# A change to a kernel

A Trainium2 kernel in Tile for eight cores. Each change is traced through the code before it is run; then its result is given, and at the end why.

## The inputs

From the reference program:

~~~python
kernel_name = 'mk_conv_preact_d1_conv_nchw256_e9570a'
_drawn_inputs = setup_float32
def setup_float32(seed: int = 0):
    np.random.seed(seed)
    _w = jnp.asarray
    def _rec_inputs():
        import jax
        import jax.numpy as jnp
        _gk = jax.random.key(0)
        x = -7.109e-05 + 0.9999 * jax.random.normal(jax.random.fold_in(_gk, 1), (16, 256, 128, 128), jnp.float32)
        return x
    x = _rec_inputs()
    def _L0_conv_setup():
        import jax, jax.numpy as jnp
        import numpy as np
        POS_IDX = np.array([0, 2, 4, 10, 14, 20, 22, 24])
        NEG_IDX = np.array([6, 7, 8, 11, 13, 16, 17, 18])
        def _build_rpdc_kernel(weight):
            C = weight.shape[0]
            w = weight.reshape(C, 1, 9)
            tap = w[:, :, 1:]
            buf = jnp.zeros((C, 1, 25), dtype=weight.dtype)
            buf = buf.at[:, :, POS_IDX].set(tap)
            buf = buf.at[:, :, NEG_IDX].set(-tap)
            return buf.reshape(C, 1, 5, 5)
        key = jax.random.key(0)
        kx, kw = jax.random.split(key)
        x = jax.random.normal(kx, (16, 256, 128, 128), dtype=jnp.float32)
        weight = jax.random.normal(kw, (256, 1, 3, 3), dtype=jnp.float32) * 0.1
        return {'x': x, 'weight': weight}
    _L0_conv_all = _L0_conv_setup()
    _L0_conv_in = {k: v for k, v in _L0_conv_all.items() if k in ('weight', )}
    del _L0_conv_all
    return {
        "x": x,
        "L0_conv_weight": _L0_conv_in["weight"],
    }
def setup_float32(seed=0):
    import zlib
    import numpy as np
    out = dict(_drawn_inputs(seed))
    spreads = {}
    factors = {}
    for name, (base, spread) in spreads.items():
        noise = np.random.default_rng([zlib.crc32(name.encode()), seed]).standard_normal(out[name].shape)
        drawn = base * np.exp(spread * noise) if base else spread * noise
        out[name] = jnp.asarray(drawn.astype(out[name].dtype))
    for name, factor in factors.items():
        out[name] = (out[name] * factor).astype(out[name].dtype)
    return out
def setup_inputs():
    return {k: jnp.asarray(v).astype(jnp.bfloat16) for k, v in setup_float32(0).items()}
~~~

## The kernel

This version passes the check below.

~~~python
import ml_dtypes
import numpy as np
import concourse.bass as bass
from concourse import mybir
from concourse.libnrt import ArmIdentity, get_dma_mask_from_physical, logical_to_physical_core_id
BF16 = mybir.dt.bfloat16
F32 = mybir.dt.float32
ALU = mybir.AluOpType
ACTF = mybir.ActivationFunctionType
N_CORES = 8
PHASES = 4
EXTRA0 = 29
OWN0 = 28
RANKS = ((4, 1, 5), (2, 6, 3, 7))
FIRST = (4, 0)
DEPTH = (5, 3)
NX = 8
EARLY = 4
NM = 11
PITCH = 66
BAND = NM * PITCH
SLOTS = [
    (None, None, 0, (4, 6, 1)),
    (None, None, 3, (5,)),
    (1, 0, 1, (6, 1)),
    (1, 0, 2, (7, 2)),
    (1, 0, 3, (8, 3)),
    (None, None, 2, (2, 7)),
    (0, 1, 1, (1, 6)),
    (0, 1, 2, (2, 7)),
    (0, 1, 3, (3, 8)),
    (None, None, 1, (4,)),
    (None, None, 4, (5, 8, 3)),
]
POS_IDX = [0, 2, 4, 10, 14, 20, 22, 24]
NEG_IDX = [6, 7, 8, 11, 13, 16, 17, 18]
TERM = {(1, i // 5 - 2, i % 5): t + 1 for t, i in enumerate(POS_IDX)}
TERM.update({(-1, i // 5 - 2, i % 5): t + 1 for t, i in enumerate(NEG_IDX)})
def _band_runs():
    left = set()
    for m, (ain, aout, dxi, taps) in enumerate(SLOTS):
        for t in taps:
            hits = [(sg, s) for s in (0, -1, 1) for sg in (1, -1)
                    if TERM.get((sg, 2 * s + (0 if ain is None else ain - aout), dxi)) == t]
            assert len(hits) == 1
            left.add((hits[0][0], m * PITCH + 1 - hits[0][1], t))
    assert len(left) == 22
    runs = []
    while left:
        best = None
        for a in sorted(left):
            for b in sorted(left):
                if b[0] == a[0] and b[1] > a[1] and b[2] > a[2]:
                    run, dc, dt = [a, b], b[1] - a[1], b[2] - a[2]
                    while (a[0], run[-1][1] + dc, run[-1][2] + dt) in left:
                        run.append((a[0], run[-1][1] + dc, run[-1][2] + dt))
                    if best is None or len(run) > len(best):
                        best = run
        best = best or [min(left)]
        two = len(best) > 1
        runs.append((best[0][0], best[0][1], best[1][1] - best[0][1] if two else 1,
                     best[0][2], best[1][2] - best[0][2] if two else 1, len(best)))
        left -= set(best)
    return runs
def input_shard_spec():
    return {}
def _credit_signals(ranks):
    table = [()] * 128
    for base in range(0, 128, 8):
        core = [logical_to_physical_core_id(base + r) for r in range(8)]
        table[core[0]] = tuple((core[r], r + 3 if r < 5 else r + 7) for r in ranks)
    return tuple(table)
CREDITS = tuple(_credit_signals(sorted(ranks)) for ranks in RANKS)
def _identity():
    return np.tile(np.eye(64, dtype=np.float32), (2, 1)).astype(ml_dtypes.bfloat16)
def kernel(tc, ins, outs):
    nc = tc.nc
    x, wt, out = ins["x"], ins["L0_conv_weight"], outs[0]
    xv = x.rearrange("b (g q c) (h a) w -> g b (c h) q (a w)", q=4, c=2, a=2)
    ov = out.rearrange("b c (h a) w -> b h c (a w)", a=2)
    from contextlib import ExitStack
    with ExitStack() as es:
        pool = lambda name, bufs, **kw: es.enter_context(tc.tile_pool(name=name, bufs=bufs, **kw))
        const = pool("const", 1)
        rpool = pool("recv", 1)
        wpool = pool("wpool", 2)
        wxpool = pool("wxpool", 1)
        xpool = pool("xpool", 1)
        npool = pool("npool", 1)
        spool = pool("spool", 3)
        small = pool("small", 4)
        dpool = pool("dpool", PHASES, space=bass.MemoryType.DRAM)
        pconv = pool("pconv", 3, space=bass.MemoryType.PSUM)
        pstat = pool("pstat", 1, space=bass.MemoryType.PSUM)
        wrev = const.tile([128, 4 * BAND], BF16, name="wrev")
        ident_d = nc.inline_tensor(_identity(), name="identity")
        ident = const.tile([128, 64], BF16, name="ident")
        wraw = const.tile([2, 32, 4, 9], BF16, name="wraw")
        def group_index(eng):
            pid = eng.partition_id()
            idx = (2 * pid + 3) % 7
            return pid, idx, idx + (OWN0 - 3) * (pid == 0)
        nc.scalar.dma_start(out=wraw[:].rearrange("c g q t -> c (g q) t"), in_=wt.rearrange("(j c) o kh kw -> c j (o kh kw)", c=2))
        nc.scalar.dma_start(out=ident[:], in_=ident_d[:, :])
        psp, isp, g0sp = group_index(nc.sync)
        eps = const.tile([128, 1], F32, name="eps")
        nc.vector.memset(eps[:], 1e-5)
        ones = const.tile([128, 128], F32, name="ones")
        nc.vector.memset(ones[:], 1.0 / 128.0)
        zeros = const.tile([128, 512], BF16, name="zeros")
        nc.vector.memset(zeros[:], 0.0)
        bands = [const.tile([2, 62 + 4 * BAND + 2], BF16, name=f"band{i}") for i in range(2)]
        nc.vector.memset(bands[0][:], 0.0)
        pdv, idv, g0dv = group_index(nc.vector)
        recv = [[rpool.tile([128, len(RANKS[t]), 2048], BF16, name=f"recv{t}_{d}") for d in range(DEPTH[t])] for t in range(2)]
        xbuf = [xpool.tile([128, 2, 4, 256], BF16, name=f"xt{i}") for i in range(NX)]
        xn = []
        for i in range(2):
            t = npool.tile([128, 4, 2, 2, 132], BF16, name=f"xn{i}")
            nc.gpsimd.memset(t[:, :, :, :, 0:2], 0.0)
            nc.gpsimd.memset(t[:, :, :, :, 130:132], 0.0)
            xn.append(t)
        steps = []
        for ph in range(PHASES):
            for i in range(8):
                steps.append((ph, i))
                if ph and i % 3 == 1 and sum(j == PHASES for j, _ in steps) < 8:
                    steps.append((PHASES, sum(j == PHASES for j, _ in steps)))
        assert len(steps) == 40 and all(j == 0 for j, _ in steps[:NX])
        def load(k, images=(0, 1), when=None):
            j, i = steps[k]
            xt = xbuf[k % NX]
            for b in images:
                if j == PHASES:
                    src, cond = xv[bass.ds(isp + (EXTRA0 - FIRST[0]), 1), 2 * i + b], has_extra
                elif j == 0:
                    src, cond = xv[bass.ds(g0sp, 1), 2 * i + b], when
                else:
                    src, cond = xv[bass.ds(isp + 7 * j, 1), 2 * i + b], not0
                src = src.rearrange("o p q e -> (o p) q e")
                for q in ((slice(0, 2), slice(2, 4)) if (k, b) == (0, 0) else (slice(0, 4),)):
                    for e in ((slice(0, 256),) if k < NX else (slice(0, 128), slice(128, 256))):
                        nc.sync.dma_start(out=xt[:, b, q, e], in_=src[:, q, e], cond=cond)
        load(0)
        is0 = nc.sync.snap(psp == 0)
        not0 = nc.sync.snap(psp > 0)
        has_extra = nc.sync.snap(isp >= FIRST[0])
        warm = const.tile([128, 1], F32, name="warm")
        nc.scalar.activation(out=warm[:], in_=eps[:], func=ACTF.Sqrt)
        runs = _band_runs()
        width = 62 + 4 * BAND + 2
        def fill_band(j, reverse=False):
            g = g0dv if j == 0 else idv + (7 * j if j < PHASES else EXTRA0 - FIRST[0])
            for sg, col, dc, tap, dt, n in runs:
                band = bands[int(reverse)][:]
                at, step = 62 + col, 1
                if reverse:
                    at, step = width - 1 - at, -1
                dst = bass.AP(tensor=band.tensor, offset=band.offset + at,
                              ap=[list(band.ap[0]), [2 * BAND * step, 2], [BAND * step, 2], [dc * step, n]])
                src = wraw[:, bass.ds(g, 1)].rearrange("c g (l p) t -> c p (g l) t", l=2)[:, :, :, tap:tap + (n - 1) * dt + 1:dt]
                nc.vector.tensor_scalar(out=dst, in0=src, scalar1=float(sg), scalar2=None, op0=ALU.mult)
        def weight_tile(j):
            return (wxpool.tile([128, 4, NM, PITCH], BF16, name="wx") if j == PHASES else
                    wpool.tile([128, 4, NM, PITCH], BF16, name="wm"))
        def spread_band(wtile, p):
            n = 2 * BAND
            for c in range(2):
                row = bands[0][c:c + 1, 0:n]
                src = bass.AP(tensor=row.tensor, offset=row.offset + 63 + p * n, ap=[list(row.ap[0]), [-1, 64], [1, n]])
                nc.sync.dma_start(out=wtile[64 * c:64 * c + 64, 2 * p:2 * p + 2].rearrange("p q m e -> p (q m e)"), in_=src)
        def copy_band():
            copy = dpool.tile([2, width], BF16, name="band_copy")
            nc.sync.dma_start(out=copy[:], in_=bands[1][:])
            return copy
        def spread_reversed(copy, cond):
            for c in range(2):
                row = copy[c:c + 1]
                src = bass.AP(tensor=row.tensor, offset=row.offset + 1, ap=[[1, 64], [1, 4 * BAND]])
                nc.sync.dma_start(out=wrev[64 * c:64 * c + 64, :], in_=src, cond=cond)
        def turn_band(wtile, p):
            r = wrev[:]
            src = bass.AP(tensor=r.tensor, offset=r.offset + 4 * BAND - 1 - p * BAND, ap=[list(r.ap[0]), [-1, BAND]])
            nc.vector.tensor_copy(wtile[:, p].rearrange("p m e -> p (m e)"), src)
        bst, mvs, scs = {}, {}, {}
        def stats_half(k, b, h):
            xt = xbuf[k % NX]
            if h == 0:
                bst[k, b] = small.tile([128, 2, 6], F32, name="st")
            nc.vector.bn_stats(out=bst[k, b][:, h, :], in_=xt[:, b, 2 * h:2 * h + 2, :].rearrange("p q e -> p (q e)"))
        def stats_aggregate(k, b):
            if b == 0:
                mvs[k] = small.tile([128, 2, 2], F32, name="mv")
            nc.vector.bn_aggr(out=mvs[k][:, b, :], in_=bst.pop((k, b))[:].rearrange("p h s -> p (h s)"))
        def stats_image(k, b):
            stats_half(k, b, 0)
            stats_half(k, b, 1)
            stats_aggregate(k, b)
        def stats_sum(k):
            mv = mvs[k]
            msq = small.tile([128, 2], F32, name="msq")
            nc.vector.tensor_tensor(out=msq[:], in0=mv[:, :, 0], in1=mv[:, :, 0], op=ALU.mult)
            nc.vector.tensor_tensor(out=mv[:, :, 1], in0=mv[:, :, 1], in1=msq[:], op=ALU.add)
            ps = pstat.tile([128, 2, 2], F32, name="ps_small")
            nc.tensor.matmul(ps[:].rearrange("p b s -> p (b s)"), ones[:], mv[:].rearrange("p b s -> p (b s)"), start=True, stop=True)
            return ps
        def stats_scale(k, ps):
            gs = small.tile([128, 2, 2], F32, name="gs")
            nc.vector.tensor_copy(gs[:].rearrange("p b s -> p (b s)"), ps[:].rearrange("p b s -> p (b s)"))
            sc = scs[k] = small.tile([128, 2, 2], F32, name="sc")
            nc.vector.tensor_tensor(out=sc[:, :, 0], in0=gs[:, :, 0], in1=gs[:, :, 0], op=ALU.mult)
            nc.vector.tensor_tensor(out=sc[:, :, 0], in0=gs[:, :, 1], in1=sc[:, :, 0], op=ALU.subtract)
            nc.scalar.activation(out=sc[:, :, 1], in_=sc[:, :, 0], func=ACTF.Sqrt, bias=eps[:, 0:1], scale=1.0)
            nc.vector.reciprocal(sc[:, :, 0], sc[:, :, 1])
            nc.vector.scalar_tensor_tensor(out=sc[:, :, 1], in0=gs[:, :, 0], scalar=-1.0, in1=sc[:, :, 0], op0=ALU.mult, op1=ALU.mult)
        def image_sum(k, b):
            mv = mvs[k][:, b]
            nc.vector.scalar_tensor_tensor(out=mv[:, 1:2], in0=mv[:, 0:1], scalar=mv[:, 0:1], in1=mv[:, 1:2], op0=ALU.mult, op1=ALU.add)
            ps = pstat.tile([128, 2], F32, name="ps_small")
            nc.tensor.matmul(ps[:], ones[:], mv, start=True, stop=True)
            return ps
        def image_scale(k, b, ps):
            if b == 0:
                scs[k] = small.tile([128, 2, 2], F32, name="sc")
            sc = scs[k][:, b]
            nc.vector.tensor_scalar(out=sc[:, 0:1], in0=ps[:, 0:1], scalar1=ps[:, 0:1], scalar2=ps[:, 1:2], op0=ALU.mult, op1=ALU.subtract)
            nc.scalar.activation(out=sc[:, 1:2], in_=sc[:, 0:1], func=ACTF.Sqrt, bias=eps[:, 0:1], scale=-1.0)
            nc.vector.reciprocal(sc[:, 0:1], sc[:, 1:2])
            nc.vector.tensor_scalar(out=sc[:, 1:2], in0=ps[:, 0:1], scalar1=sc[:, 0:1], scalar2=-1.0, op0=ALU.mult, op1=ALU.mult)
        def normalise(k, images=(0, 1), pieces=(slice(0, 4),)):
            xk, xt, sc = xn[k % 2], xbuf[k % NX], scs[k]
            for b in images:
                for q in pieces:
                    nc.vector.tensor_scalar(out=xk[:, q, b, :, 2:130], in0=xt[:, b, q].rearrange("p q (a w) -> p q a w", a=2),
                                            scalar1=sc[:, b, 0:1], scalar2=sc[:, b, 1:2], op0=ALU.mult, op1=ALU.add)
        def conv_mat(k, m, o, c, q, b, lane):
            P = slice(64 * c, 64 * c + 64)
            if m < 0:
                lhsT, rhs = ident[P, :], xbuf[k % NX][P, b, q, :].rearrange("p (a w) -> p a w", a=2)
            else:
                ain, aout, dxi, _ = SLOTS[m]
                lhsT, xk = weights[steps[k][0]][P, 2 * (q % 2) + q // 2, m, 0:64], xn[k % 2]
                if ain is None:
                    rhs = xk[P, q, b, :, dxi:dxi + 128]
                else:
                    o, rhs = o[:, aout, :], xk[P, q, b, ain, dxi:dxi + 128]
            nc.tensor.matmul(o, lhsT, rhs, start=(m == -1), stop=(m == NM - 1), tile_position=(64 * c, 64 * lane))
        def conv_pair(k, pc, hq):
            for q2 in range(2):
                for m in range(-1, NM):
                    for c in range(2):
                        for b in range(2):
                            conv_mat(k, m, pc[64 * b:64 * b + 64, c, q2], c, 2 * hq + q2, b, b)
        def conv_image(k, pc, hq, b, mats):
            for m in mats:
                for c in range(2):
                    for q2 in range(2):
                        conv_mat(k, m, pc[64 * q2:64 * q2 + 64, c, 0], c, hq + 2 * q2, b, q2)
        def evacuate(stage, hq, pc):
            nc.scalar.activation(out=stage[:, 2 * hq:2 * hq + 2].rearrange("p q c e -> p c q e"),
                                 in_=pc[:].rearrange("p c q a w -> p c q (a w)"), func=ACTF.Identity)
        def evacuate_image(stage, hq, b, pc):
            nc.scalar.activation(out=stage[:, 2 * b + hq], in_=pc[:, :, 0].rearrange("p c a w -> p c (a w)"), func=ACTF.Identity)
        count = [0, 0]
        def back(k, stage):
            j, i = steps[k]
            jobs = []
            for half in ((0, 1) if k == 0 else (None,)):
                for t in ((0,) if j == PHASES else (0, 1)):
                    n = count[t]
                    count[t] += 1
                    d = n % DEPTH[t]
                    slot = recv[t][d]
                    inc = None
                    if n >= DEPTH[t]:
                        inc = cc.remote_sem_update_broadcast(credit[t][d], signals=CREDITS[t], release=[slot[:]]).ins.remote_sem_inc()
                    jobs.append((half, t, d, slot, inc))
            rows = lambda half: slice(0, 128) if half is None else slice(64 * half, 64 * half + 64)
            for arm in tc.SwitchCoreId([mybir.EngineType.Pool], n=128):
                r = arm.logical % 8
                base = arm.logical - r
                p0 = logical_to_physical_core_id(base)
                pa0 = ArmIdentity(p0, n=128).pa
                if k == 0 and r == 0:
                    cc.wait_entry_barrier(synchronizes=[])
                for half, t, d, slot, inc in jobs:
                    if inc is not None:
                        cc.wait_inc(credit[t][d], inc, block_collective=True)
                    if r == 0:
                        tot = (1 if half is None else 2) * sum(get_dma_mask_from_physical(logical_to_physical_core_id(base + o), p0).bit_count() for o in RANKS[t])
                        cc.wait_inc(arrived[t][d], tot, acquire=[slot[rows(half)]])
                    elif r in RANKS[t]:
                        s, mask = RANKS[t].index(r), get_dma_mask_from_physical(arm.pa.phys, p0)
                        flat = stage[:].rearrange("p q c e -> p (q c e)")
                        if half is None:
                            parts = [(slot[:, s], flat)]
                        else:
                            parts = [(slot[rows(half), s, 1024 * l:1024 * l + 1024], flat[64 * l:64 * l + 64, 1024 * half:1024 * half + 1024])
                                     for l in range(2)]
                        for dst, src in parts:
                            cc.remote_dma(dst, src, remote_sem=arrived[t][d], pid=pa0.pnc, routing_id=pa0.rid, dma_engine_mask=mask)
            for half, t, d, slot, inc in jobs:
                g = EXTRA0 if j == PHASES else 7 * j + FIRST[t]
                imgs = range(2) if half is None else (half,)
                for b in imgs:
                    o = ov[2 * i + b]
                    if t == 0 and j == 0 and half is None:
                        nc.sync.dma_start(out=o[:, 8 * OWN0:8 * OWN0 + 8, :],
                                          in_=stage[64 * b:64 * b + 64].rearrange("p q c e -> p (q c) e"), cond=is0)
                    elif t == 0 and j == 0:
                        for l in range(2):
                            nc.sync.dma_start(out=o[:, 8 * OWN0 + 4 * l:8 * OWN0 + 4 * l + 4, :],
                                              in_=stage[64 * l:64 * l + 64, 2 * b:2 * b + 2].rearrange("p q c e -> p (q c) e"), cond=is0)
                for b in imgs:
                    nc.sync.dma_start(out=ov[2 * i + b][:, 8 * g:8 * (g + len(RANKS[t])), :],
                                      in_=slot[64 * b:64 * b + 64].rearrange("p s (c e) -> p (s c) e", c=8), cond=is0)
        cc = es.enter_context(tc.collective(replica_groups=[list(range(8))], shared_outs=[s[:] for ring in recv for s in ring],
                                            sems=2 * sum(DEPTH)))
        sems = list(cc.sems)
        arrived = [[sems.pop() for _ in range(n)] for n in DEPTH]
        credit = [[sems.pop() for _ in range(n)] for n in DEPTH]
        def psum():
            return pconv.tile([128, 2, 2, 2, 128], F32, name="pc")
        es.enter_context(tc.manual_schedule())
        idle = pstat.tile([128, 512], F32, name="ps_idle")
        def keep_warm(n):
            for _ in range(n):
                nc.tensor.matmul(idle[:], zeros[:, 0:128], zeros[:], start=True, stop=True)
        halves = (slice(0, 4, 2), slice(1, 4, 2))
        weights = {0: weight_tile(0)}
        keep_warm(10)
        fill_band(0)
        spread_band(weights[0], 0)
        spread_band(weights[0], 1)
        for k in range(1, NX):
            load(k, when=None if k < EARLY else is0)
        nc.gpsimd.memset(bands[1][:], 0.0)
        nc.gpsimd.memset(wrev[:], 0.0)
        stage = spool.tile([128, 4, 2, 256], BF16, name="stage")
        convs = list(range(NM))
        stats_image(0, 0)
        pc = [psum(), psum()]
        conv_image(0, pc[0], 0, 0, [-1])
        conv_image(0, pc[1], 1, 0, [-1])
        ps = image_sum(0, 0)
        keep_warm(3)
        stats_half(0, 1, 0)
        image_scale(0, 0, ps)
        normalise(0, (0,), halves)
        stats_half(0, 1, 1)
        stats_aggregate(0, 1)
        conv_image(0, pc[0], 0, 0, convs)
        ps = image_sum(0, 1)
        stats_half(1, 0, 0)
        image_scale(0, 1, ps)
        normalise(0, (1,), halves)
        conv_image(0, pc[1], 1, 0, convs)
        evacuate_image(stage, 0, 0, pc[0])
        evacuate_image(stage, 1, 0, pc[1])
        stats_half(1, 0, 1)
        stats_aggregate(1, 0)
        stats_image(1, 1)
        for hq in range(2):
            pc = psum()
            conv_image(0, pc, hq, 1, [-1] + convs)
            evacuate_image(stage, hq, 1, pc)
        ps = stats_sum(1)
        stats_scale(1, ps)
        normalise(1)
        back(0, stage)
        load(EARLY, when=not0)
        fills = {1: 1, 6: PHASES, 11: 2, 21: 3}
        turns = {3: (1, 0), 4: (1, 1), 5: (1, 2), 6: (1, 3), 9: (PHASES, 0, 1, 2, 3)}
        turns.update({10 * j - 7 + p: (j, p) for j in (2, 3) for p in range(4)})
        for k in range(1, len(steps)):
            stage = spool.tile([128, 4, 2, 256], BF16, name="stage")
            if k + 1 < len(steps):
                stats_image(k + 1, 0)
                stats_image(k + 1, 1)
            pc = psum()
            conv_pair(k, pc, 0)
            evacuate(stage, 0, pc)
            if k + 1 < len(steps):
                ps = stats_sum(k + 1)
                stats_scale(k + 1, ps)
                normalise(k + 1)
            pc = psum()
            conv_pair(k, pc, 1)
            evacuate(stage, 1, pc)
            back(k, stage)
            if k + EARLY < len(steps):
                load(k + EARLY, when=not0)
            if k in turns:
                j, *ps = turns[k]
                if j not in weights:
                    weights[j] = weight_tile(j)
                for p in ps:
                    turn_band(weights[j], p)
            if k - 1 in fills:
                spread_reversed(copy, has_extra if fills[k - 1] == PHASES else not0)
            if k in fills:
                fill_band(fills[k], reverse=True)
                copy = copy_band()
~~~

## The check

Each version is built for the chip and then run in the instruction-level simulator with its race detector on. The run must end, and the outputs must be finite and agree with the reference within bounds. A version can fail by a data race, a semaphore race, a deadlock, NaN or inf, wrong values, a read of memory that it has not written, or a refusal by the build. The simulator fills memory that was never written with NaN and refuses most reads of bytes that still belong to an earlier tile. Tile gives a tile its slot at its first write; tiles of one tag take their slots in the order in which the code first writes them, while other ready work may be reordered; a deadlock over slots is found when the kernel is built. The race detector takes semaphore waits and drains, with what follows from them, as order. Queue order serves between TensorE's matmuls and transposes, except in the row-tile case below; on another engine it does not order a compute instruction's write after an earlier compute instruction's read, whatever the distance. It also counts as data races, when nothing orders them, two engines on one PSUM bank and 32-partition quadrant, reads included; two matmuls from different row tiles of one tiling mode into one bank and quadrant; and two Pool instructions in which different Q7 cores both read or both write the same 16 partitions, the cores being counted from each operand's start partition. A wait on an engine's compute instruction covers its earlier compute instructions. Most reads of SBUF or PSUM bytes last written under another tensor's name are refused, padding included.

## Change 1, to the kernel above

~~~diff
--- before.py
+++ after.py
@@ -11,10 +11,12 @@
 PHASES = 4
 EXTRA0 = 29
 OWN0 = 28
-RANKS = ((4, 1, 5), (2, 6, 3, 7))
+RANKS = ((4, 1, 5), (2, 6, 3, 7), (7,))
 FIRST = (4, 0)
-DEPTH = (5, 3)
-NX = 8
+DEPTH = (5, 3, 2)
+NX = 6
+OWN = 6
+IMAGE_STEPS = 2
 EARLY = 4
 NM = 11
 PITCH = 66
@@ -112,7 +114,7 @@
         bands = [const.tile([2, 62 + 4 * BAND + 2], BF16, name=f"band{i}") for i in range(2)]
         nc.vector.memset(bands[0][:], 0.0)
         pdv, idv, g0dv = group_index(nc.vector)
-        recv = [[rpool.tile([128, len(RANKS[t]), 2048], BF16, name=f"recv{t}_{d}") for d in range(DEPTH[t])] for t in range(2)]
+        recv = [[rpool.tile([128, len(RANKS[t]), 2048], BF16, name=f"recv{t}_{d}") for d in range(DEPTH[t])] for t in range(len(RANKS))]
         xbuf = [xpool.tile([128, 2, 4, 256], BF16, name=f"xt{i}") for i in range(NX)]
         xn = []
         for i in range(2):
@@ -126,7 +128,7 @@
                 steps.append((ph, i))
                 if ph and i % 3 == 1 and sum(j == PHASES for j, _ in steps) < 8:
                     steps.append((PHASES, sum(j == PHASES for j, _ in steps)))
-        assert len(steps) == 40 and all(j == 0 for j, _ in steps[:NX])
+        assert len(steps) == 40 and all(j == 0 for j, _ in steps[:8])
         def load(k, images=(0, 1), when=None):
             j, i = steps[k]
             xt = xbuf[k % NX]
@@ -144,7 +146,7 @@
         load(0)
         is0 = nc.sync.snap(psp == 0)
         not0 = nc.sync.snap(psp > 0)
-        has_extra = nc.sync.snap(isp >= FIRST[0])
+        has_extra = nc.sync.snap((psp > 0) * (isp >= OWN0 - EXTRA0 + FIRST[0]))
         warm = const.tile([128, 1], F32, name="warm")
         nc.scalar.activation(out=warm[:], in_=eps[:], func=ACTF.Sqrt)
         runs = _band_runs()
@@ -261,20 +263,23 @@
                                  in_=pc[:].rearrange("p c q a w -> p c q (a w)"), func=ACTF.Identity)
         def evacuate_image(stage, hq, b, pc):
             nc.scalar.activation(out=stage[:, 2 * b + hq], in_=pc[:, :, 0].rearrange("p c a w -> p c (a w)"), func=ACTF.Identity)
-        count = [0, 0]
+        count = [0, 0, 0]
         def back(k, stage):
             j, i = steps[k]
             jobs = []
-            for half in ((0, 1) if k == 0 else (None,)):
-                for t in ((0,) if j == PHASES else (0, 1)):
-                    n = count[t]
-                    count[t] += 1
+            for half in ((0, 1) if k < IMAGE_STEPS else (None,)):
+                for t in ((0, 2) if j == PHASES else (0, 1)):
+                    if t == 2 and i < OWN:
+                        continue
+                    ranks = RANKS[t]
+                    n = count[t] - (half == 1)
+                    count[t] = n + 1
                     d = n % DEPTH[t]
                     slot = recv[t][d]
                     inc = None
-                    if n >= DEPTH[t]:
+                    if n >= DEPTH[t] and half != 1:
                         inc = cc.remote_sem_update_broadcast(credit[t][d], signals=CREDITS[t], release=[slot[:]]).ins.remote_sem_inc()
-                    jobs.append((half, t, d, slot, inc))
+                    jobs.append((half, t, d, slot, inc, ranks, second[t][k] if half == 1 else arrived[t][d]))
             rows = lambda half: slice(0, 128) if half is None else slice(64 * half, 64 * half + 64)
             for arm in tc.SwitchCoreId([mybir.EngineType.Pool], n=128):
                 r = arm.logical % 8
@@ -283,13 +288,13 @@
                 pa0 = ArmIdentity(p0, n=128).pa
                 if k == 0 and r == 0:
                     cc.wait_entry_barrier(synchronizes=[])
-                for half, t, d, slot, inc in jobs:
+                for half, t, d, slot, inc, ranks, sem in jobs:
                     if inc is not None:
                         cc.wait_inc(credit[t][d], inc, block_collective=True)
                     if r == 0:
-                        tot = (1 if half is None else 2) * sum(get_dma_mask_from_physical(logical_to_physical_core_id(base + o), p0).bit_count() for o in RANKS[t])
-                        cc.wait_inc(arrived[t][d], tot, acquire=[slot[rows(half)]])
-                    elif r in RANKS[t]:
+                        tot = (1 if half is None else 2) * sum(get_dma_mask_from_physical(logical_to_physical_core_id(base + o), p0).bit_count() for o in ranks)
+                        cc.wait_inc(sem, tot, acquire=[slot[rows(half)]])
+                    elif r in ranks:
                         s, mask = RANKS[t].index(r), get_dma_mask_from_physical(arm.pa.phys, p0)
                         flat = stage[:].rearrange("p q c e -> p (q c e)")
                         if half is None:
@@ -298,27 +303,28 @@
                             parts = [(slot[rows(half), s, 1024 * l:1024 * l + 1024], flat[64 * l:64 * l + 64, 1024 * half:1024 * half + 1024])
                                      for l in range(2)]
                         for dst, src in parts:
-                            cc.remote_dma(dst, src, remote_sem=arrived[t][d], pid=pa0.pnc, routing_id=pa0.rid, dma_engine_mask=mask)
-            for half, t, d, slot, inc in jobs:
-                g = EXTRA0 if j == PHASES else 7 * j + FIRST[t]
+                            cc.remote_dma(dst, src, remote_sem=sem, pid=pa0.pnc, routing_id=pa0.rid, dma_engine_mask=mask)
+            for half, t, d, slot, inc, ranks, sem in jobs:
+                g = (EXTRA0, None, OWN0)[t] if j == PHASES else 7 * j + FIRST[t]
                 imgs = range(2) if half is None else (half,)
                 for b in imgs:
                     o = ov[2 * i + b]
-                    if t == 0 and j == 0 and half is None:
+                    if t == 0 and j == 0 and i < OWN and half is None:
                         nc.sync.dma_start(out=o[:, 8 * OWN0:8 * OWN0 + 8, :],
                                           in_=stage[64 * b:64 * b + 64].rearrange("p q c e -> p (q c) e"), cond=is0)
-                    elif t == 0 and j == 0:
+                    elif t == 0 and j == 0 and i < OWN:
                         for l in range(2):
                             nc.sync.dma_start(out=o[:, 8 * OWN0 + 4 * l:8 * OWN0 + 4 * l + 4, :],
                                               in_=stage[64 * l:64 * l + 64, 2 * b:2 * b + 2].rearrange("p q c e -> p (q c) e"), cond=is0)
                 for b in imgs:
-                    nc.sync.dma_start(out=ov[2 * i + b][:, 8 * g:8 * (g + len(RANKS[t])), :],
+                    nc.sync.dma_start(out=ov[2 * i + b][:, 8 * g:8 * (g + len(ranks)), :],
                                       in_=slot[64 * b:64 * b + 64].rearrange("p s (c e) -> p (s c) e", c=8), cond=is0)
         cc = es.enter_context(tc.collective(replica_groups=[list(range(8))], shared_outs=[s[:] for ring in recv for s in ring],
-                                            sems=2 * sum(DEPTH)))
+                                            sems=2 * (sum(DEPTH) + IMAGE_STEPS) - DEPTH[2]))
         sems = list(cc.sems)
         arrived = [[sems.pop() for _ in range(n)] for n in DEPTH]
-        credit = [[sems.pop() for _ in range(n)] for n in DEPTH]
+        second = [[sems.pop() for _ in range(IMAGE_STEPS)] for _ in range(2)]
+        credit = [[sems.pop() for _ in range(n)] for n in DEPTH[:2]]
         def psum():
             return pconv.tile([128, 2, 2, 2, 128], F32, name="pc")
         es.enter_context(tc.manual_schedule())
@@ -336,43 +342,47 @@
             load(k, when=None if k < EARLY else is0)
         nc.gpsimd.memset(bands[1][:], 0.0)
         nc.gpsimd.memset(wrev[:], 0.0)
-        stage = spool.tile([128, 4, 2, 256], BF16, name="stage")
-        convs = list(range(NM))
+        units = [(k, b) for k in range(IMAGE_STEPS) for b in range(2)]
         stats_image(0, 0)
-        pc = [psum(), psum()]
-        conv_image(0, pc[0], 0, 0, [-1])
-        conv_image(0, pc[1], 1, 0, [-1])
+        pcs = [psum(), psum()]
+        for hq in range(2):
+            conv_image(0, pcs[hq], hq, 0, [-1])
         ps = image_sum(0, 0)
         keep_warm(3)
         stats_half(0, 1, 0)
         image_scale(0, 0, ps)
         normalise(0, (0,), halves)
-        stats_half(0, 1, 1)
-        stats_aggregate(0, 1)
-        conv_image(0, pc[0], 0, 0, convs)
-        ps = image_sum(0, 1)
-        stats_half(1, 0, 0)
-        image_scale(0, 1, ps)
-        normalise(0, (1,), halves)
-        conv_image(0, pc[1], 1, 0, convs)
-        evacuate_image(stage, 0, 0, pc[0])
-        evacuate_image(stage, 1, 0, pc[1])
-        stats_half(1, 0, 1)
-        stats_aggregate(1, 0)
-        stats_image(1, 1)
-        for hq in range(2):
-            pc = psum()
-            conv_image(0, pc, hq, 1, [-1] + convs)
-            evacuate_image(stage, hq, 1, pc)
-        ps = stats_sum(1)
-        stats_scale(1, ps)
-        normalise(1)
-        back(0, stage)
-        load(EARLY, when=not0)
-        fills = {1: 1, 6: PHASES, 11: 2, 21: 3}
-        turns = {3: (1, 0), 4: (1, 1), 5: (1, 2), 6: (1, 3), 9: (PHASES, 0, 1, 2, 3)}
+        for n, (k, b) in enumerate(units):
+            after = units[n + 1:] + [(IMAGE_STEPS, 0), (IMAGE_STEPS, 1)]
+            kn, bn = after[0]
+            if b == 0:
+                stage = spool.tile([128, 4, 2, 256], BF16, name="stage")
+            stats_half(kn, bn, 1)
+            stats_aggregate(kn, bn)
+            if kn == IMAGE_STEPS:
+                stats_image(kn, 1)
+            pc = pcs[0] if n == 0 else psum()
+            conv_image(k, pc, 0, b, range(0 if n == 0 else -1, NM))
+            evacuate_image(stage, 0, b, pc)
+            if kn < IMAGE_STEPS:
+                ps = image_sum(kn, bn)
+                stats_half(*after[1], 0)
+                image_scale(kn, bn, ps)
+                normalise(kn, (bn,), halves)
+            pc = pcs[1] if n == 0 else psum()
+            conv_image(k, pc, 1, b, range(0 if n == 0 else -1, NM))
+            evacuate_image(stage, 1, b, pc)
+            if kn == IMAGE_STEPS:
+                ps = stats_sum(kn)
+                stats_scale(kn, ps)
+                normalise(kn)
+            if b == 1:
+                back(k, stage)
+                load(k + EARLY, when=not0)
+        fills = {2: 1, 6: PHASES, 11: 2, 21: 3}
+        turns = {4: (1, 0), 5: (1, 1), 6: (1, 2, 3), 9: (PHASES, 0, 1, 2, 3)}
         turns.update({10 * j - 7 + p: (j, p) for j in (2, 3) for p in range(4)})
-        for k in range(1, len(steps)):
+        for k in range(IMAGE_STEPS, len(steps)):
             stage = spool.tile([128, 4, 2, 256], BF16, name="stage")
             if k + 1 < len(steps):
                 stats_image(k + 1, 0)
~~~

### Trace

1. The diff in order:
   - Constants: a third rank set `(7,)`, `DEPTH` (5, 3, 2), `NX` 6, `OWN` 6, `IMAGE_STEPS` 2.
   - `recv` gains two tiles `[128, 1, 2048]`; the `steps` assert now has the literal 8.
   - `has_extra` becomes a product and lets in index 3.
   - `back` puts both halves of steps 0 and 1 into one slot, with a `second` semaphore for half 1, and adds ring 2 for late extra steps.
   - Own-group writes stop at `i < OWN`; the semaphore pool is recounted.
   - The prologue becomes a loop over four (step, image) units.
   - `fills` and `turns` move, and the main loop starts at 2.

2. Space. Ring 2 adds 2 × 1 × 2048 × 2 = 8192 bytes per partition. `xbuf` loses two tiles of 2·4·256·2 = 4096, again 8192. The SBUF total is unchanged. PSUM is untouched: three `pc` tiles of two banks, plus `ps_small` and `ps_idle`, make 8.

3. Does core 0 miss data at steps 6 and 7? The prologue loads 1..5, with 4 and 5 under `is0`. `load(6, when=not0)` and `load(7, when=not0)` skip core 0. Core 0 then reads `xbuf[0]` and `xbuf[1]`, which hold steps 0 and 1: finite, written under the same tensor. Its results there count only if written out, and `j == 0 and i < OWN` stops both branches at i = 6, so images 12..15 of group 28 must come from elsewhere.

4. Who computes those? `idx = (2*pid+3) % 7` gives pid 0→3, 1→5, 2→0, 3→2, 4→4, 5→6, 6→1, 7→3. The new threshold is 28 − 29 + 4 = 3, so `has_extra` holds for pids 4, 1, 5 and 7, with `psp > 0` excluding core 0. The load index is `isp + 25`: 28 for core 7, 29..31 for the others. `fill_band(PHASES)` uses `idv + 25`, so weights agree. The same `has_extra` lets core 7 spread its reversed band into `wrev`. In `back`, t = 2 runs for extra i = 6, 7, and `g = (29, None, 28)[2]` is 28. Images 2i+b are 12..15. Group 28 is thus covered exactly once: 0..11 from core 0's stage, 12..15 from ring 2.

5. The product of two comparisons is integer 0 or 1 and is snapped like its neighbours; the code already adds `(OWN0 - 3) * (pid == 0)` to an index. No printed line makes the product illegal.

6. Counts in `back`. At k = 0, half 0: n = 0, count 1, d = 0, `arrived[t][0]`. Half 1: n = 1 − 1 = 0, count 1, same slot, `second[t][0]`. At k = 1 n = 1, with `second[t][1]`. At k = 2 n = 2. Ring 1 first wants credit at k = 3 (n = 3, d = 0), ring 0 at k = 5, so halves never need one. Ring 2 has n = 0 and 1, below depth 2, so `credit[2]`, which does not exist, is never indexed.

7. Could one wait be met by the other half's increments? The two halves use different semaphores. Each is awaited for twice the mask bits, matching the two `parts` transfers per sender. `arrived[0][0]` returns only at n = 5, after the broadcast with `release=[slot[:]]`, which must follow the output reads of both halves. `second` entries are used once each. The Trainium skill's DMA page warns that two in-flight DMAs sharing a semaphore can satisfy an early wait; here each wait takes the full sum of its transfers.

8. Half layout. Rows `64*half..` of slot d take column piece `1024*l` from `flat[64*l:64*l+64, 1024*half:...]`. `evacuate_image` writes `stage[:, 2*b + hq]` with q2 on the partition half, and q = hq + 2·q2, so column block l = q2 holds q = 2l + hq. That is right for step 1 as for step 0. Output reads `slot[64*b:64*b+64]` lie in the rows acquired.

9. Semaphores: 10 arrived + 4 second + 8 credit = 22; the request is 2·(10 + 2) − 2 = 22. No pop fails.

10. Unit loop by hand.
    - n = 0 (0,0): finishes statistics for (0,1), convs `pcs[0]`, evacuates, sums (0,1), starts (1,0), normalises image 1, convs `pcs[1]`.
    - n = 1 (0,1): finishes (1,0), convs from −1, starts (1,1), scales (1,0) into a new `scs[1]`, normalises into `xn[1]`, then `back(0)`, `load(4)`.
    - n = 2 (1,0): new stage, finishes (1,1), starts (2,0).
    - n = 3 (1,1): `after` is (2,0), (2,1); it finishes (2,0), does all of (2,1), then `stats_sum(2)` and `normalise(2)`, `back(1)`, `load(5)`.
    
    Every h = 0 precedes its h = 1, and `mvs`/`scs` are made at b = 0.

11. Is there a slot cycle? `ps_small` alternates sum and scale, so each tile is read before the next is written. `st` has four slots and each is popped by its aggregate. At most two `pc` tiles are held before a new one. ACT sees the first evacuation before the square root; that evacuation waits for the preceding conv, and the conv for an earlier normalise among other earlier work. No wait points forward. `normalise(2)` overwrites `xn[0]` after step 0's convs in program order, and Tile supplies the wait.

12. PSUM. `conv_image` puts row tile c in bank c of the pair (`pc[..., c, 0]`, stride 2 KiB), so different row tiles never share a bank. m = −1 starts each tile; for n = 0 it was issued before the loop, and then `range(0, NM)` continues. ACT drains one pair while PE writes another. That is bank-safe.

13. `xbuf` with 6. `load(k+4)` overwrites step k − 2's buffer: at k = 2 buffer 0, at k = 20 step 18's, at k = 35 step 33's. Step k − 2's convolution precedes it, and normalise has reached only k + 1. Step 4 is loaded at `back(0)` for the others, while its statistics come at k = 3.

14. Weight timing. Fill at 2, `copy` set, spread at 3, turns at 4 and 5, then parts 2 and 3 at 6: four parts before phase 1 starts at k = 8. The PHASES fill at 6 is spread at 7, after the turns; `wx` turns at 9, and the first extra step is 10. `weights[2]` takes the slot of `weights[0]` at 13, last used at 7.

15. Forecast: no fault was found. The riskiest new access is the shared slot for two halves, closed by `second[t][k]` and the row-limited acquire; next is group 28's tail, closed by `psp > 0`, the threshold 3 and `g` = 28. The unseen collective library leaves some doubt about ring 2 and the extra semaphores. The version should pass.

Verdict before the run: it passes the check (chance of passing: 84 in 100).

### Result

The version passed the check.

## Why change 1 passed

A near version failed with a semaphore race:

~~~text
concourse.bass_interp.WorkerRaceCondition: Worker process crashed during simulation: 3 (exit code 1), 4 (exit code 1), 7 (exit code 1)
Worker 3 raised bass_rust.SemaphoreRace: core 0 (I-21076) increments semaphore 101:collective_0_88 from 8 to 9 and is ordered neither after Pool (I-42300)'s wait for it >= 8 nor after core 0 (I-19228) (incremented it to 8), which that wait counted: on hardware it may land first and be what that wait saw instead.
(The other workers' errors are in this exception's `raised`, and on stderr.)
~~~

From that version to this one (the hunks that bear on the fault; 2 others are left out):

~~~diff
--- before.py
+++ after.py
@@ -12,7 +12,7 @@
 EXTRA0 = 29
 OWN0 = 28
-RANKS = ((4, 1, 5), (2, 6, 3, 7))
+RANKS = ((4, 1, 5), (2, 6, 3, 7), (7,))
 FIRST = (4, 0)
-DEPTH = (5, 3)
+DEPTH = (5, 3, 2)
 NX = 6
 OWN = 6
@@ -264,15 +264,13 @@
         def evacuate_image(stage, hq, b, pc):
             nc.scalar.activation(out=stage[:, 2 * b + hq], in_=pc[:, :, 0].rearrange("p c a w -> p c (a w)"), func=ACTF.Identity)
-        count = [0, 0]
+        count = [0, 0, 0]
         def back(k, stage):
             j, i = steps[k]
             jobs = []
             for half in ((0, 1) if k < IMAGE_STEPS else (None,)):
-                for t in range(2):
+                for t in ((0, 2) if j == PHASES else (0, 1)):
+                    if t == 2 and i < OWN:
+                        continue
                     ranks = RANKS[t]
-                    if j == PHASES and t == 1:
-                        if i < OWN:
-                            continue
-                        ranks = ranks[-1:]
                     n = count[t] - (half == 1)
                     count[t] = n + 1
@@ -320,13 +318,12 @@
                                               in_=stage[64 * l:64 * l + 64, 2 * b:2 * b + 2].rearrange("p q c e -> p (q c) e"), cond=is0)
                 for b in imgs:
-                    s0 = RANKS[t].index(ranks[0])
                     nc.sync.dma_start(out=ov[2 * i + b][:, 8 * g:8 * (g + len(ranks)), :],
-                                      in_=slot[64 * b:64 * b + 64, s0:].rearrange("p s (c e) -> p (s c) e", c=8), cond=is0)
+                                      in_=slot[64 * b:64 * b + 64].rearrange("p s (c e) -> p (s c) e", c=8), cond=is0)
         cc = es.enter_context(tc.collective(replica_groups=[list(range(8))], shared_outs=[s[:] for ring in recv for s in ring],
-                                            sems=2 * (sum(DEPTH) + IMAGE_STEPS)))
+                                            sems=2 * (sum(DEPTH) + IMAGE_STEPS) - DEPTH[2]))
         sems = list(cc.sems)
         arrived = [[sems.pop() for _ in range(n)] for n in DEPTH]
-        second = [[sems.pop() for _ in range(IMAGE_STEPS)] for _ in DEPTH]
-        credit = [[sems.pop() for _ in range(n)] for n in DEPTH]
+        second = [[sems.pop() for _ in range(IMAGE_STEPS)] for _ in range(2)]
+        credit = [[sems.pop() for _ in range(n)] for n in DEPTH[:2]]
         def psum():
             return pconv.tile([128, 2, 2, 2, 128], F32, name="pc")
~~~

The most breakable place is the credit handshake. Core 0 broadcasts a credit for slot `d` once its slot reads are done, and each sender's Pool waits for it (`block_collective=True`). Nothing else here holds core 0's next credit behind that wait: before that credit, core 0's `wait_inc` on `arrived` holds its later accesses to that slot, and the credit waits for the reads of that slot, so sends into other slots do not order it. The order runs wait, this sender's push, core 0's `arrived` count, slot read, next credit, so every sender that waits must also send on that turn, unless the next credit is ordered in another way after that wait, or after the increments which that wait counted.

The near version sent rank 7's share of extra steps 6 and 7 through ring 1 with `ranks = ranks[-1:]`, so ranks 2, 6 and 3 waited for the credit and sent nothing. Extra step 6 is ring-1 use n = 26, slot 2. Credits there begin at n = 5, so n = 26 carries the 8th and n = 29 the 9th. The message says "from 8 to 9", ordered after neither the wait nor the earlier increment. The pair is likely these two; three silent ranks fit three crashed workers, though the worker-to-rank map is not printed.

The passing code gives rank 7 its own ring. `((0, 2) if j == PHASES else (0, 1))` leaves rings 0 and 1 with every rank sending on every use. Ring 2 is used twice at depth 2, so `n >= DEPTH[t]` never holds and it needs no credit. The deciding rule is in the message, applied to the code.

On a chip. No chip run of this version is shown, and a pass in the simulator leaves that open.

The trace in hindsight. The forecast was right. Step 6 came nearest: ring 2 has n = 0 and 1 against depth 2, hence no credit. It read this as avoiding a missing `credit[2]`, not as removing a race. Step 7 tested the `arrived` and `second` counts but never asked what orders one credit after a sender's wait for the previous one, which is the risk the near version met. Step 5 rested on no printed line making the product illegal, and step 15 left doubt over ring 2 and the extra semaphores; the pass settles both for the build and simulator.

To carry over. When a slot ring with credits gains a turn in which only some of its ranks send, check that every rank waiting for a slot's credit also sends into that same slot on that turn, or that the next credit is ordered in another way after that wait or after the increments which that wait counted; a send into another slot before the next credit does not order the next increment after that wait unless that credit waits for its arrival.
